# A change to a kernel

A Trainium2 kernel in raw Bass. Each change is traced through the code before it is run; then its result is given, and at the end why.

## The kernel

This version passes the check below.

~~~python
from contextlib import ExitStack
import concourse.bass as bass
from concourse import mybir
F32 = mybir.dt.float32
I32 = mybir.dt.int32
U8 = mybir.dt.uint8
ALU = mybir.AluOpType
ACT = mybir.ActivationFunctionType
P = 128
LATE_TABLES = (23, 24)
LATE = len(LATE_TABLES)
SLOTS = 4
BY_SYNC = [(0, 2), (0, 3)]
BY_SCALAR = [(0, 1)]
REGS = 32
ROWS_A_STEP = 4
PICK_TABLE = 12
PICK_FROM = 2
PICK_RING = 6
PICK_PIECE = 4
W1_CUTS = [0, 2, 8, 17, 26]
def build(nc, num, cat, tables, w_wide, b_wide, W1, b1, W2, b2, W3, b3, out):
    B, NUM = num.shape
    T, V, D = tables.shape
    H1, H2 = W2.shape
    CH = B // P
    KH = H1 // P
    K0 = NUM + 1
    BODY = T - LATE
    TILES = LATE * CH
    ROW = D * 4
    PER = V // P
    REST = V - PER * P
    BLOCKS = PER + 1
    PW = (CH - PICK_FROM) * P
    PC = PICK_FROM * P
    PIECES = PER // PICK_PIECE + 1
    assert 0 < REST <= P and PER % PICK_PIECE == 0
    assert LATE == 2 and B == CH * P and D == P and H2 == P and KH == 2 and T * CH <= P and W1_CUTS[-1] == T
    assert all(t == 0 for t, c in BY_SYNC + BY_SCALAR)
    OTHERS = [t for t in range(2, T) if t not in LATE_TABLES]
    HALVES = {t: [(t, lo, lo + CH // 2) for lo in range(0, CH, CH // 2)] for t in OTHERS}
    HALVES[PICK_TABLE].remove((PICK_TABLE, PICK_FROM, CH))
    PARTS = [(1, 0, CH)] + [part for t in OTHERS[:-4] for part in HALVES[t]] + [(0, 0, CH - 1)]
    PARTS += [part for t in OTHERS[-4:-2] for part in HALVES[t]] + [(0, CH - 1, CH)]
    PARTS += [part for t in OTHERS[-2:] for part in HALVES[t]]
    LAST = len(PARTS)
    assert sum(hi - lo for t, lo, hi in PARTS) == BODY * CH - (CH - PICK_FROM) and PARTS[0][1:] == (0, CH)
    PICK_PARTS = (4, LAST - 16)
    PICK_END = LAST - 15
    def blocks(i):
        lo, hi = PICK_PARTS
        return range((i - lo) * BLOCKS // (hi - lo), (i + 1 - lo) * BLOCKS // (hi - lo)) if lo <= i < hi else range(0)
    def rows_apart(t, c):
        return (t, c) in BY_SYNC + BY_SCALAR
    BODY_TILES = [(0, 0)] + [(t, c) for t, lo, hi in PARTS for c in range(lo, hi) if (t, c) != (0, 0) and not rows_apart(t, c)]
    def part_of(t, c):
        return next(i for i, (u, lo, hi) in enumerate(PARTS) if u == t and lo <= c < hi)
    def by_pool(i):
        t, lo, hi = PARTS[i]
        return sum(not rows_apart(t, c) for c in range(lo, hi))
    rows = tables.rearrange("t v d -> (t v) d")
    row_bytes = tables.bitcast(U8).rearrange("t v d -> t (v d)")
    ctx = ExitStack()
    with ctx:
        def sb(name, shape, dt=F32):
            return ctx.enter_context(nc.sbuf_tensor(name, shape, dt))
        def bank(name):
            return ctx.enter_context(nc.psum_tensor(name, [P, 512], F32))
        def sem(name):
            return ctx.enter_context(nc.semaphore(name))
        def chunk(c):
            return slice(c * P, (c + 1) * P)
        def late_turn(n):
            return turn[(LAST + n) % 2][:, 0:P]
        def total_of(c):
            return total[c % 2][:, 0:D]
        first_cat = sb("first_cat", [P, 1], I32)
        first_lim = sb("first_lim", [P, 1])
        first_neg = sb("first_neg", [P, 1])
        first_row = sb("first_row", [P, 1], I32)
        cat_sb = sb("cat_sb", [T * CH, P], I32)
        cat_lim = sb("cat_lim", [T * CH, P])
        cat_neg = sb("cat_neg", [T * CH, P])
        cat_row = sb("cat_row", [T * CH, P])
        cat_byte = sb("cat_byte", [T * CH, P], I32)
        base = sb("base", [P, T, CH], I32)
        row_idx = sb("row_idx", [P, T * CH], I32)
        ident = sb("ident", [P, P])
        w1 = sb("w1", [P, T, H1])
        w1_num = sb("w1_num", [NUM, H1])
        vec_rows = sb("vec_rows", [KH + 2, P])
        vec_cols = sb("vec_cols", [P, KH + 2])
        b1_col, b2_col, w3_col = vec_cols[:, 0:KH], vec_cols[:, KH:KH + 1], vec_cols[:, KH + 1:KH + 2]
        ones = sb("ones", [P, D])
        w3_wide = sb("w3_wide", [P, D])
        w_wide_sb = sb("w_wide_sb", [K0, 1])
        w2 = sb("w2", [P, KH, H2])
        b3_sb = sb("b3_sb", [P, 1])
        table_warm = sb("table_warm", [1, 1])
        num_sb = sb("num_sb", [P, CH, K0])
        num_t = sb("num_t", [K0, B])
        wide = sb("wide", [P, CH])
        emb = sb("emb", [P, T, CH, D])
        emb_t = sb("emb_t", [P, SLOTS, B])
        emb_sum = sb("emb_sum", [P, B])
        late_t = sb("late_t", [P, TILES, P])
        h1 = sb("h1", [P, KH, B])
        h2 = sb("h2", [H2, B])
        late_sum = sb("late_sum", [P, CH, D])
        y = sb("y", [P, CH, D])
        block_rows = sb("block_rows", [P, BLOCKS, D])
        pick_cat = sb("pick_cat", [P, PW], I32)
        pick_lim = sb("pick_lim", [P, PW])
        pick_neg = sb("pick_neg", [P, PW])
        pick_row = sb("pick_row", [P, PW])
        row_int = sb("row_int", [P, BLOCKS], I32)
        row_no = sb("row_no", [P, BLOCKS])
        hot = sb("hot", [P, PICK_RING, PW])
        pick_t = sb("pick_t", [P, PW])
        first_layer = [bank(f"first_layer{k}") for k in range(KH)]
        turn = [bank(f"turn{i}") for i in range(2)]
        mlp = [bank(f"mlp{i}") for i in range(2)]
        total = [bank(f"total{i}") for i in range(2)]
        idx_bank, num_bank = mlp
        pick_bank = total[0]
        wide_cols, vec_place = mlp[0][:, 0:CH], mlp[1][:, 0:KH + 2]
        first_loaded = sem("first_loaded")
        cat_loaded = sem("cat_loaded")
        num_loaded = sem("num_loaded")
        w1_num_loaded = sem("w1_num_loaded")
        small_loaded = sem("small_loaded")
        w1_loaded = [sem(f"w1_loaded{i}") for i in range(len(W1_CUTS) - 1)]
        ident_steps = sem("ident_steps")
        base_ready = sem("base_ready")
        ones_ready = sem("ones_ready")
        vecs_ready = sem("vecs_ready")
        w3_ready = sem("w3_ready")
        first_steps = sem("first_steps")
        cat_steps = sem("cat_steps")
        index_turned = sem("index_turned")
        rows_ready = sem("rows_ready")
        bytes_ready = sem("bytes_ready")
        fetched = {tile: sem(f"fetched{tile[0]}_{tile[1]}") for tile in BY_SYNC + BY_SCALAR}
        pick_cat_loaded = sem("pick_cat_loaded")
        blocks_loaded = [sem(f"blocks_loaded{i}") for i in range(PIECES)]
        row_int_ready = sem("row_int_ready")
        row_no_ready = sem("row_no_ready")
        pick_steps = sem("pick_steps")
        hot_ready = sem("hot_ready")
        hot_used = sem("hot_used")
        pick_copied = sem("pick_copied")
        pick_added = sem("pick_added")
        num_turned = sem("num_turned")
        num_copied = sem("num_copied")
        wide_done = sem("wide_done")
        vecs_turned = sem("vecs_turned")
        wide_ready = sem("wide_ready")
        gathered = [sem(f"gathered{t}_{lo}") for t, lo, hi in PARTS]
        turned = sem("turned")
        copied = sem("copied")
        added = sem("added")
        used = sem("used")
        late_gathered = [sem(f"late_gathered{n}") for n in range(TILES)]
        late_turned = sem("late_turned")
        late_copied = sem("late_copied")
        late_summed = sem("late_summed")
        h1_low_done = sem("h1_low_done")
        h1_high_done = sem("h1_high_done")
        h1_low_ready = sem("h1_low_ready")
        h1_high_ready = sem("h1_high_ready")
        h2_done = sem("h2_done")
        h2_ready = sem("h2_ready")
        final_done = sem("final_done")
        y_ready = sem("y_ready")
        stored = sem("stored")
        SMALL = 7
        def load_piece(eng, i):
            lo, hi = i * PICK_PIECE, (i + 1) * PICK_PIECE
            if hi <= PER:
                eng.dma_start(block_rows[:, lo:hi, :],
                              tables[PICK_TABLE, 0:PER * P, :].rearrange("(p j) d -> p j d", j=PER)[:, lo:hi, :]
                              ).then_inc(blocks_loaded[i], 16)
            else:
                eng.dma_start(block_rows[0:REST, PER, :], tables[PICK_TABLE, PER * P:V, :]).then_inc(blocks_loaded[i], 16)
        def load_places(eng, t, c, lo):
            regs = [eng.alloc_register(f"at{c}_{lo + i}") for i in range(REGS)]
            eng.load(regs, cat_byte[t * CH + c:t * CH + c + 1, lo:lo + REGS])
            return regs
        def fetch_row(eng, reg, t, c, b):
            at = eng.snap(reg, donate=True, min_val=0, max_val=(V - 1) * ROW)
            eng.dma_start(emb[b:b + 1, t, c, :].bitcast(U8), row_bytes[t:t + 1, bass.ds(at, ROW)]
                          ).then_inc(fetched[t, c], 16)
        block = ctx.enter_context(nc.Block())
        @block.sync
        def _(sp):
            with nc.allow_non_contiguous_dma(reason="one index for each partition"):
                sp.dma_start(first_cat[:, :], cat[0:1, 0:P].rearrange("a p -> p a")).then_inc(first_loaded, 16)
            for i, loaded in enumerate(w1_loaded):
                lo, hi = W1_CUTS[i], W1_CUTS[i + 1]
                sp.dma_start(w1[:, lo:hi, :], W1[NUM + lo * D:NUM + hi * D, :].rearrange("(t d) n -> d t n", d=D)
                             ).then_inc(loaded, 16)
            sp.wait_ge(bytes_ready, 1)
            for t, c in BY_SYNC:
                for lo in range(0, P, REGS):
                    regs = load_places(sp, t, c, lo)
                    for i in range(REGS):
                        fetch_row(sp, regs[i], t, c, lo + i)
                    del regs
            for c in range(CH):
                sp.wait_ge(y_ready, c + 1)
                sp.dma_start(out[chunk(c), :], y[:, c, :]).then_inc(stored, 16)
            sp.wait_ge(stored, 16 * CH)
        @block.gpsimd
        def _(gp):
            nc.gpsimd.memset(ident[:, :], 0.0).then_inc(ident_steps, 1)
            gp.wait_ge(ident_steps, 1)
            nc.gpsimd.affine_select(out=ident[:, :], in_=ident[:, :], compare_op=ALU.not_equal, fill=1.0,
                                    base=0, pattern=[[-1, P]], channel_multiplier=1).then_inc(ident_steps, 1)
            nc.gpsimd.iota(base[:, :, :], pattern=[[V, T], [0, CH]], base=0,
                           channel_multiplier=0).then_inc(base_ready, 1)
            nc.gpsimd.iota(row_int[:, 0:PER], pattern=[[1, PER]], base=0, channel_multiplier=PER
                           ).then_inc(row_int_ready, 1)
            nc.gpsimd.iota(row_int[:, PER:BLOCKS], pattern=[[1, 1]], base=PER * P, channel_multiplier=1
                           ).then_inc(row_int_ready, 1)
            def gather(t, c, index, landed):
                nc.gpsimd.indirect_dma_start(emb[:, t, c, :], None, rows, bass.IndirectOffsetOnAxis(ap=index, axis=0)
                                             ).then_inc(landed, 16)
            def column(t, c):
                return row_idx[:, t * CH + c:t * CH + c + 1]
            gp.wait_ge(first_steps, 3)
            gather(0, 0, first_row[:, :], gathered[part_of(0, 0)])
            gp.wait_ge(rows_ready, 1)
            for t, c in BODY_TILES[1:]:
                gather(t, c, column(t, c), gathered[part_of(t, c)])
            for n in range(TILES):
                c, g = divmod(n, LATE)
                gather(LATE_TABLES[g], c, column(LATE_TABLES[g], c), late_gathered[n])
        @block.tensor
        def _(pe):
            pe.wait_ge(ident_steps, 2)
            pe.wait_ge(cat_steps, 3)
            nc.tensor.transpose(idx_bank[:, 0:T * CH], cat_row[:, :],
                                ident[0:T * CH, 0:T * CH]).then_inc(index_turned, 1)
            pe.wait_ge(num_loaded, 16)
            pe.wait_ge(ones_ready, 1)
            for c in range(CH):
                mm = nc.tensor.transpose(num_bank[0:K0, chunk(c)], num_sb[:, c, :], ident[:, :])
            mm.then_inc(num_turned, 1)
            pe.wait_ge(num_copied, 1)
            pe.wait_ge(w1_num_loaded, 16)
            for k in range(KH):
                nc.tensor.matmul(first_layer[k][:, :], w1_num[:, chunk(k)], num_t[0:NUM, :], start=True, stop=True)
            pe.wait_ge(small_loaded, 16 * SMALL)
            for c in range(CH):
                mm = nc.tensor.matmul(wide_cols[:, c:c + 1], num_t[:, chunk(c)], w_wide_sb[:, :],
                                      start=True, stop=True)
            mm.then_inc(wide_done, 1)
            nc.tensor.transpose(vec_place, vec_rows[:, :],
                                ident[0:KH + 2, 0:KH + 2]).then_inc(vecs_turned, 1)
            def turn_part(i):
                t, lo, hi = PARTS[i]
                if by_pool(i):
                    pe.wait_ge(gathered[i], 16 * by_pool(i))
                if i >= 2:
                    pe.wait_ge(added, i - 1)
                for c in range(lo, hi):
                    if (t, c) in fetched:
                        pe.wait_ge(fetched[t, c], 16 * P)
                    mm = nc.tensor.transpose(turn[i % 2][:, chunk(c)], emb[:, t, c, :], ident[:, :])
                mm.then_inc(turned, 1)
            def wait_w1(t, seen=set()):
                part = max(i for i, lo in enumerate(W1_CUTS) if lo <= t)
                if part not in seen:
                    pe.wait_ge(w1_loaded[part], 16)
                    seen.add(part)
            def sum_part(i):
                t, lo, hi = PARTS[i]
                cols = slice(lo * P, hi * P)
                wait_w1(t)
                pe.wait_ge(copied, i + 1)
                for k in range(KH):
                    mm = nc.tensor.matmul(first_layer[k][:, cols], w1[:, t, chunk(k)], emb_t[:, i % SLOTS, cols],
                                          start=False, stop=False, skip_group_check=True)
                mm.then_inc(used, 1)
            def pick_block(j):
                if j % PICK_PIECE == 0:
                    pe.wait_ge(blocks_loaded[j // PICK_PIECE], 16)
                pe.wait_ge(hot_ready, j + 1)
                n = P if j < PER else REST
                mm = nc.tensor.matmul(pick_bank[:, 0:PW], block_rows[0:n, j, :], hot[0:n, j % PICK_RING, :],
                                      start=(j == 0), stop=(j == PER))
                mm.then_inc(hot_used, 1)
            def sum_picked():
                pe.wait_ge(pick_copied, 1)
                for k in range(KH):
                    nc.tensor.matmul(first_layer[k][:, PC:B], w1[:, PICK_TABLE, chunk(k)], pick_t[:, :],
                                     start=False, stop=False, skip_group_check=True)
            for i in range(LAST):
                turn_part(i)
                for j in blocks(i):
                    pick_block(j)
                sum_part(i)
                if i == PICK_END:
                    sum_picked()
            def turn_tile(n):
                c, g = divmod(n, LATE)
                pe.wait_ge(late_gathered[n], 16)
                if n < 2:
                    pe.wait_ge(added, LAST - 1 + n)
                else:
                    pe.wait_ge(late_copied, n - 1)
                nc.tensor.transpose(late_turn(n), emb[:, LATE_TABLES[g], c, :], ident[:, :]
                                    ).then_inc(late_turned, 1)
            def sum_tile(n):
                c, g = divmod(n, LATE)
                pe.wait_ge(late_copied, n + 1)
                for k, (done, ready) in enumerate([(h1_low_done, h1_low_ready), (h1_high_done, h1_high_ready)]):
                    if c >= 1 and g == 0:
                        pe.wait_ge(ready, c)
                    mm = nc.tensor.matmul(first_layer[k][:, chunk(c)], w1[:, LATE_TABLES[g], chunk(k)], late_t[:, n, :],
                                          start=False, stop=False, skip_group_check=True)
                    if g == LATE - 1:
                        mm.then_inc(done, 1)
            def begin_total(c):
                if c == 0:
                    pe.wait_ge(added, LAST)
                    pe.wait_ge(pick_added, 1)
                if c >= 2:
                    pe.wait_ge(y_ready, c - 1)
                nc.tensor.matmul(total_of(c), emb_sum[:, chunk(c)], ident[:, :],
                                 start=True, stop=False, skip_group_check=True)
            def add_late(c):
                pe.wait_ge(late_summed, c + 1)
                nc.tensor.matmul(total_of(c), ident[:, :], late_sum[:, c, :],
                                 start=False, stop=False, skip_group_check=True)
            def layer2(c):
                for k, ready in enumerate([h1_low_ready, h1_high_ready]):
                    pe.wait_ge(ready, c + 1)
                    mm = nc.tensor.matmul(mlp[c % 2][:, 0:P], w2[:, k, :], h1[:, k, chunk(c)],
                                          start=(k == 0), stop=(k == KH - 1))
                mm.then_inc(h2_done, 1)
            def layer3(c):
                pe.wait_ge(h2_ready, c + 1)
                if c == 0:
                    pe.wait_ge(w3_ready, 1)
                nc.tensor.matmul(total_of(c), h2[:, chunk(c)], w3_wide[:, :],
                                 start=False, stop=True, skip_group_check=True).then_inc(final_done, 1)
            for c in range(CH):
                n = c * LATE
                turn_tile(n)
                if c >= 1:
                    add_late(c - 1)
                    layer2(c - 1)
                sum_tile(n)
                turn_tile(n + 1)
                begin_total(c)
                if c >= 1:
                    layer3(c - 1)
                sum_tile(n + 1)
            add_late(CH - 1)
            layer2(CH - 1)
            layer3(CH - 1)
        @block.vector
        def _(dve):
            nc.vector.memset(num_sb[:, :, NUM:K0], 1.0).then_inc(ones_ready, 1)
            nc.vector.memset(ones[:, :], 1.0).then_inc(ones_ready, 1)
            dve.wait_ge(first_loaded, 16)
            nc.vector.tensor_scalar(first_lim[:, :], first_cat[:, :], float(-V), float(V - 1), ALU.max, ALU.min
                                    ).then_inc(first_steps, 1)
            dve.wait_ge(cat_loaded, 16)
            nc.vector.tensor_scalar(cat_lim[:, :], cat_sb[:, :], float(-V), float(V - 1), ALU.max, ALU.min
                                    ).then_inc(cat_steps, 1)
            dve.wait_ge(first_steps, 1)
            nc.vector.tensor_scalar(first_neg[:, :], first_lim[:, :], 0.0, float(V), ALU.is_lt, ALU.mult
                                    ).then_inc(first_steps, 1)
            dve.wait_ge(cat_steps, 1)
            nc.vector.tensor_scalar(cat_neg[:, :], cat_lim[:, :], 0.0, float(V), ALU.is_lt, ALU.mult
                                    ).then_inc(cat_steps, 1)
            dve.wait_ge(first_steps, 2)
            nc.vector.tensor_tensor(first_row[:, :], first_neg[:, :], first_lim[:, :], ALU.add
                                    ).then_inc(first_steps, 1)
            dve.wait_ge(cat_steps, 2)
            nc.vector.tensor_tensor(cat_row[:, :], cat_neg[:, :], cat_lim[:, :], ALU.add).then_inc(cat_steps, 1)
            dve.wait_ge(base_ready, 1)
            dve.wait_ge(index_turned, 1)
            nc.vector.tensor_tensor(row_idx[:, :], idx_bank[:, 0:T * CH], base[:, :, :].rearrange("p t c -> p (t c)"),
                                    ALU.add).then_inc(rows_ready, 1)
            nc.vector.tensor_scalar(cat_byte[:, :], cat_row[:, :], float(ROW), None, ALU.mult).then_inc(bytes_ready, 1)
            dve.wait_ge(num_turned, 1)
            nc.vector.tensor_copy(num_t[:, :], num_bank[0:K0, :]).then_inc(num_copied, 1)
            dve.wait_ge(wide_done, 1)
            dve.wait_ge(small_loaded, 16 * SMALL)
            nc.vector.tensor_scalar(wide[:, :], wide_cols, 0.0, b3_sb[:, 0:1], ALU.max, ALU.add
                                    ).then_inc(wide_ready, 1)
            dve.wait_ge(vecs_turned, 1)
            nc.vector.tensor_copy(vec_cols[:, :], vec_place).then_inc(vecs_ready, 1)
            dve.wait_ge(vecs_ready, 1)
            dve.wait_ge(ones_ready, 2)
            nc.vector.tensor_scalar(w3_wide[:, :], ones[:, :], w3_col, None, ALU.mult).then_inc(w3_ready, 1)
            dve.wait_ge(row_int_ready, 2)
            nc.vector.tensor_copy(row_no[:, :], row_int[:, :]).then_inc(row_no_ready, 1)
            dve.wait_ge(pick_cat_loaded, 16)
            nc.vector.tensor_scalar(pick_lim[:, :], pick_cat[:, :], float(-V), float(V - 1), ALU.max, ALU.min
                                    ).then_inc(pick_steps, 1)
            dve.wait_ge(pick_steps, 1)
            nc.vector.tensor_scalar(pick_neg[:, :], pick_lim[:, :], 0.0, float(V), ALU.is_lt, ALU.mult
                                    ).then_inc(pick_steps, 1)
            dve.wait_ge(pick_steps, 2)
            nc.vector.tensor_tensor(pick_row[:, :], pick_neg[:, :], pick_lim[:, :], ALU.add).then_inc(pick_steps, 1)
            dve.wait_ge(pick_steps, 3)
            dve.wait_ge(row_no_ready, 1)
            def hot_block(j):
                if j >= PICK_RING:
                    dve.wait_ge(hot_used, j - PICK_RING + 1)
                nc.vector.tensor_scalar(hot[:, j % PICK_RING, :], pick_row[:, :], row_no[:, j:j + 1], None, ALU.is_equal
                                        ).then_inc(hot_ready, 1)
            for j in blocks(PICK_PARTS[0]):
                hot_block(j)
            for i, (_, lo, hi) in enumerate(PARTS):
                cols = slice(lo * P, hi * P)
                dve.wait_ge(copied, i + 1)
                if i == 0:
                    nc.vector.tensor_copy(emb_sum[:, :], turn[0][:, :]).then_inc(added, 1)
                else:
                    dve.wait_ge(added, i)
                    if i > PICK_END:
                        dve.wait_ge(pick_added, 1)
                    nc.vector.tensor_tensor(emb_sum[:, cols], turn[i % 2][:, cols], emb_sum[:, cols], ALU.add
                                            ).then_inc(added, 1)
                if i >= PICK_PARTS[0]:
                    for j in blocks(i + 1):
                        hot_block(j)
                if i == PICK_END:
                    dve.wait_ge(pick_copied, 1)
                    dve.wait_ge(added, i + 1)
                    nc.vector.tensor_tensor(emb_sum[:, PC:B], pick_bank[:, 0:PW], emb_sum[:, PC:B], ALU.add
                                            ).then_inc(pick_added, 1)
            def relu_h1_high(c):
                dve.wait_ge(h1_high_done, c + 1)
                nc.vector.tensor_scalar(h1[:, 1, chunk(c)], first_layer[1][:, chunk(c)], b1_col[:, 1:2], 0.0,
                                        ALU.add, ALU.max).then_inc(h1_high_ready, 1)
            def relu_h2(c):
                dve.wait_ge(h2_done, c + 1)
                nc.vector.tensor_scalar(h2[:, chunk(c)], mlp[c % 2][:, 0:P], b2_col, 0.0, ALU.add, ALU.max
                                        ).then_inc(h2_ready, 1)
            def sum_late(c):
                for n in range(c * LATE, (c + 1) * LATE):
                    dve.wait_ge(late_gathered[n], 16)
                nc.vector.tensor_tensor(late_sum[:, c, :], emb[:, LATE_TABLES[0], c, :], emb[:, LATE_TABLES[1], c, :], ALU.add
                                        ).then_inc(late_summed, 1)
            for c in range(CH):
                sum_late(c)
                relu_h1_high(c)
                relu_h2(c)
        @block.scalar
        def _(act):
            act.dma_start(cat_sb[:, :], cat.rearrange("t (c p) -> (t c) p", p=P)).then_inc(cat_loaded, 16)
            act.wait_ge(ones_ready, 1)
            act.dma_start(num_sb[:, :, 0:NUM], num.rearrange("(c p) k -> p c k", p=P)).then_inc(num_loaded, 16)
            act.dma_start(w1_num[:, :], W1[0:NUM, :]).then_inc(w1_num_loaded, 16)
            act.dma_start(w_wide_sb[0:NUM, :], w_wide).then_inc(small_loaded, 16)
            act.dma_start(w_wide_sb[NUM:K0, :], b_wide.unsqueeze(0)).then_inc(small_loaded, 16)
            act.dma_start(b3_sb[:, :], b3.partition_broadcast(P)).then_inc(small_loaded, 16)
            act.dma_start(vec_rows[0:KH, :], b1.rearrange("(k p) -> k p", p=P)).then_inc(small_loaded, 16)
            act.dma_start(vec_rows[KH:KH + 1, :], b2.unsqueeze(0)).then_inc(small_loaded, 16)
            act.dma_start(vec_rows[KH + 1:KH + 2, :], W3.rearrange("p a -> a p")).then_inc(small_loaded, 16)
            act.dma_start(w2[:, :, :], W2.rearrange("(k p) n -> p k n", p=P)).then_inc(small_loaded, 16)
            act.dma_start(pick_cat[:, :], cat[PICK_TABLE, PC:B].partition_broadcast(P)).then_inc(pick_cat_loaded, 16)
            act.wait_ge(ident_steps, 2)
            nc.scalar.activation(table_warm[:, :], ident[0:1, 0:1], ACT.Sigmoid)
            act.wait_ge(bytes_ready, 1)
            places = [(t, c, b) for t, c in BY_SCALAR for b in range(P)]
            regs = []
            for i, (_, lo, hi) in enumerate(PARTS):
                cols = slice(lo * P, hi * P)
                act.wait_ge(turned, i + 1)
                if i >= SLOTS:
                    act.wait_ge(used, i - SLOTS + 1)
                nc.scalar.copy(emb_t[:, i % SLOTS, cols], turn[i % 2][:, cols]).then_inc(copied, 1)
                if i == PICK_PARTS[1] - 1:
                    act.wait_ge(hot_used, BLOCKS)
                    nc.scalar.copy(pick_t[:, :], pick_bank[:, 0:PW]).then_inc(pick_copied, 1)
                if i < PIECES:
                    load_piece(act, i)
                for t, c, b in places[i * ROWS_A_STEP:(i + 1) * ROWS_A_STEP]:
                    if b % REGS == 0:
                        regs = load_places(act, t, c, b)
                    fetch_row(act, regs.pop(0), t, c, b)
            def copy_tile(n):
                act.wait_ge(late_turned, n + 1)
                nc.scalar.copy(late_t[:, n, :], late_turn(n)).then_inc(late_copied, 1)
            def relu_h1_low(c):
                act.wait_ge(h1_low_done, c + 1)
                nc.scalar.activation(h1[:, 0, chunk(c)], first_layer[0][:, chunk(c)], ACT.Relu,
                                     bias=b1_col[:, 0:1]).then_inc(h1_low_ready, 1)
            def squash(c):
                act.wait_ge(final_done, c + 1)
                nc.scalar.activation(y[:, c, :], total_of(c), ACT.Sigmoid,
                                     bias=wide[:, c:c + 1]).then_inc(y_ready, 1)
            act.wait_ge(vecs_ready, 1)
            act.wait_ge(wide_ready, 1)
            for c in range(CH):
                copy_tile(c * LATE)
                copy_tile(c * LATE + 1)
                if c >= 1:
                    squash(c - 1)
                relu_h1_low(c)
            squash(CH - 1)
_NAMES = ["r_numerical", "r_cat_features", "L0_rec_tables", "L0_rec_w_wide", "L0_rec_b_wide", "L0_rec_W1",
          "L0_rec_b1", "L0_rec_W2", "L0_rec_b2", "L0_rec_W3", "L0_rec_b3"]
def kernel(**inputs):
    import numpy as np
    import concourse.bacc as bacc
    from concourse import mybir
    from concourse.bass_utils import run_bass_kernel_spmd
    nc = bacc.Bacc("TRN2", target_bir_lowering=False, num_devices=1)
    arrays, args = {}, []
    for name in _NAMES:
        a = np.ascontiguousarray(inputs[name])
        arrays[f"in_{name}"] = a
        args.append(nc.dram_tensor(f"in_{name}", a.shape, mybir.dt.from_np(a.dtype), kind="ExternalInput").ap())
    shape = (inputs["r_numerical"].shape[0], inputs["L0_rec_tables"].shape[2])
    args.append(nc.dram_tensor("out", shape, mybir.dt.float32, kind="ExternalOutput").ap())
    build(nc, *args)
    result = run_bass_kernel_spmd(nc, [arrays], core_ids=[0])
    return result.results[0]["out"]
~~~

## The check

Each version is built for the chip and then run in the instruction-level simulator with its race detector on. The run must end, and the outputs must be finite and agree with the reference within bounds. A version can fail by a data race, a semaphore race, a deadlock, NaN or inf, wrong values, a read of memory that it has not written, or a refusal by the build. The simulator fills memory that was never written with NaN and refuses most reads of bytes that still belong to an earlier tile. The race detector takes semaphore waits and drains, with what follows from them, as order. Queue order serves between TensorE's matmuls and transposes, except in the row-tile case below; on another engine it does not order a compute instruction's write after an earlier compute instruction's read, whatever the distance. It also counts as data races, when nothing orders them, two engines on one PSUM bank and 32-partition quadrant, reads included; two matmuls from different row tiles of one tiling mode into one bank and quadrant; and two Pool instructions in which different Q7 cores both read or both write the same 16 partitions, the cores being counted from each operand's start partition. A wait on an engine's compute instruction covers its earlier compute instructions. Most reads of SBUF or PSUM bytes last written under another tensor's name are refused, padding included.

## Change 1, to the kernel above

~~~diff
--- before.py
+++ after.py
@@ -9,13 +9,13 @@
 P = 128
 LATE_TABLES = (23, 24)
 LATE = len(LATE_TABLES)
-SLOTS = 4
+SLOTS = 6
 BY_SYNC = [(0, 2), (0, 3)]
 BY_SCALAR = [(0, 1)]
 REGS = 32
 ROWS_A_STEP = 4
 PICK_TABLE = 12
-PICK_FROM = 2
+PICK_HALF = 1
 PICK_RING = 6
 PICK_PIECE = 4
 W1_CUTS = [0, 2, 8, 17, 26]
@@ -32,33 +32,34 @@
     PER = V // P
     REST = V - PER * P
     BLOCKS = PER + 1
-    PW = (CH - PICK_FROM) * P
-    PC = PICK_FROM * P
+    HALF = CH // 2
+    HW = HALF * P
     PIECES = PER // PICK_PIECE + 1
     assert 0 < REST <= P and PER % PICK_PIECE == 0
     assert LATE == 2 and B == CH * P and D == P and H2 == P and KH == 2 and T * CH <= P and W1_CUTS[-1] == T
     assert all(t == 0 for t, c in BY_SYNC + BY_SCALAR)
-    OTHERS = [t for t in range(2, T) if t not in LATE_TABLES]
-    HALVES = {t: [(t, lo, lo + CH // 2) for lo in range(0, CH, CH // 2)] for t in OTHERS}
-    HALVES[PICK_TABLE].remove((PICK_TABLE, PICK_FROM, CH))
-    PARTS = [(1, 0, CH)] + [part for t in OTHERS[:-4] for part in HALVES[t]] + [(0, 0, CH - 1)]
-    PARTS += [part for t in OTHERS[-4:-2] for part in HALVES[t]] + [(0, CH - 1, CH)]
-    PARTS += [part for t in OTHERS[-2:] for part in HALVES[t]]
+    OTHERS = [t for t in range(1, T) if t not in LATE_TABLES]
+    PARTS = [(t, q) for t in OTHERS[:-4] for q in range(2)] + [(0, 0)]
+    PARTS += [(t, q) for t in OTHERS[-4:-2] for q in range(2)] + [(0, 1)]
+    PARTS += [(t, q) for t in OTHERS[-2:] for q in range(2)]
+    PARTS.remove((PICK_TABLE, PICK_HALF))
     LAST = len(PARTS)
-    assert sum(hi - lo for t, lo, hi in PARTS) == BODY * CH - (CH - PICK_FROM) and PARTS[0][1:] == (0, CH)
+    assert HALF == 2 and LAST == BODY * 2 - 1 and PARTS[0][1] == 0 and PARTS[1][1] == 1
     PICK_PARTS = (4, LAST - 16)
     PICK_END = LAST - 15
+    def tiles(i):
+        t, q = PARTS[i]
+        return [(t, q + 2 * j) for j in range(HALF)]
     def blocks(i):
         lo, hi = PICK_PARTS
         return range((i - lo) * BLOCKS // (hi - lo), (i + 1 - lo) * BLOCKS // (hi - lo)) if lo <= i < hi else range(0)
     def rows_apart(t, c):
         return (t, c) in BY_SYNC + BY_SCALAR
-    BODY_TILES = [(0, 0)] + [(t, c) for t, lo, hi in PARTS for c in range(lo, hi) if (t, c) != (0, 0) and not rows_apart(t, c)]
+    BODY_TILES = [(0, 0)] + [tile for i in range(LAST) for tile in tiles(i) if tile != (0, 0) and not rows_apart(*tile)]
     def part_of(t, c):
-        return next(i for i, (u, lo, hi) in enumerate(PARTS) if u == t and lo <= c < hi)
+        return PARTS.index((t, c % 2))
     def by_pool(i):
-        t, lo, hi = PARTS[i]
-        return sum(not rows_apart(t, c) for c in range(lo, hi))
+        return sum(not rows_apart(t, c) for t, c in tiles(i))
     rows = tables.rearrange("t v d -> (t v) d")
     row_bytes = tables.bitcast(U8).rearrange("t v d -> t (v d)")
     ctx = ExitStack()
@@ -75,6 +76,12 @@
             return turn[(LAST + n) % 2][:, 0:P]
         def total_of(c):
             return total[c % 2][:, 0:D]
+        def first_half(k, q):
+            return first_layer[q][:, k * HW:(k + 1) * HW]
+        def first_chunk(k, c):
+            return first_layer[c % 2][:, k * HW + c // 2 * P:k * HW + (c // 2 + 1) * P]
+        def sum_chunk(c):
+            return emb_sum[:, c % 2, chunk(c // 2)]
         first_cat = sb("first_cat", [P, 1], I32)
         first_lim = sb("first_lim", [P, 1])
         first_neg = sb("first_neg", [P, 1])
@@ -102,23 +109,23 @@
         num_t = sb("num_t", [K0, B])
         wide = sb("wide", [P, CH])
         emb = sb("emb", [P, T, CH, D])
-        emb_t = sb("emb_t", [P, SLOTS, B])
-        emb_sum = sb("emb_sum", [P, B])
+        emb_t = sb("emb_t", [P, SLOTS, HW])
+        emb_sum = sb("emb_sum", [P, 2, HW])
         late_t = sb("late_t", [P, TILES, P])
         h1 = sb("h1", [P, KH, B])
         h2 = sb("h2", [H2, B])
         late_sum = sb("late_sum", [P, CH, D])
         y = sb("y", [P, CH, D])
         block_rows = sb("block_rows", [P, BLOCKS, D])
-        pick_cat = sb("pick_cat", [P, PW], I32)
-        pick_lim = sb("pick_lim", [P, PW])
-        pick_neg = sb("pick_neg", [P, PW])
-        pick_row = sb("pick_row", [P, PW])
+        pick_cat = sb("pick_cat", [P, HW], I32)
+        pick_lim = sb("pick_lim", [P, HW])
+        pick_neg = sb("pick_neg", [P, HW])
+        pick_row = sb("pick_row", [P, HW])
         row_int = sb("row_int", [P, BLOCKS], I32)
         row_no = sb("row_no", [P, BLOCKS])
-        hot = sb("hot", [P, PICK_RING, PW])
-        pick_t = sb("pick_t", [P, PW])
-        first_layer = [bank(f"first_layer{k}") for k in range(KH)]
+        hot = sb("hot", [P, PICK_RING, HW])
+        pick_t = sb("pick_t", [P, HW])
+        first_layer = [bank(f"first_layer{q}") for q in range(2)]
         turn = [bank(f"turn{i}") for i in range(2)]
         mlp = [bank(f"mlp{i}") for i in range(2)]
         total = [bank(f"total{i}") for i in range(2)]
@@ -156,7 +163,7 @@
         wide_done = sem("wide_done")
         vecs_turned = sem("vecs_turned")
         wide_ready = sem("wide_ready")
-        gathered = [sem(f"gathered{t}_{lo}") for t, lo, hi in PARTS]
+        gathered = [sem(f"gathered{t}_{q}") for t, q in PARTS]
         turned = sem("turned")
         copied = sem("copied")
         added = sem("added")
@@ -249,8 +256,11 @@
             mm.then_inc(num_turned, 1)
             pe.wait_ge(num_copied, 1)
             pe.wait_ge(w1_num_loaded, 16)
-            for k in range(KH):
-                nc.tensor.matmul(first_layer[k][:, :], w1_num[:, chunk(k)], num_t[0:NUM, :], start=True, stop=True)
+            for q in range(2):
+                cols = num_t[0:NUM, :].rearrange("n (j q p) -> n q j p", j=HALF, q=2)[:, q, :, :]
+                for k in range(KH):
+                    nc.tensor.matmul(first_half(k, q), w1_num[:, chunk(k)], cols, start=(k == 0), stop=(k == KH - 1),
+                                     skip_group_check=True)
             pe.wait_ge(small_loaded, 16 * SMALL)
             for c in range(CH):
                 mm = nc.tensor.matmul(wide_cols[:, c:c + 1], num_t[:, chunk(c)], w_wide_sb[:, :],
@@ -259,15 +269,14 @@
             nc.tensor.transpose(vec_place, vec_rows[:, :],
                                 ident[0:KH + 2, 0:KH + 2]).then_inc(vecs_turned, 1)
             def turn_part(i):
-                t, lo, hi = PARTS[i]
                 if by_pool(i):
                     pe.wait_ge(gathered[i], 16 * by_pool(i))
                 if i >= 2:
                     pe.wait_ge(added, i - 1)
-                for c in range(lo, hi):
+                for j, (t, c) in enumerate(tiles(i)):
                     if (t, c) in fetched:
                         pe.wait_ge(fetched[t, c], 16 * P)
-                    mm = nc.tensor.transpose(turn[i % 2][:, chunk(c)], emb[:, t, c, :], ident[:, :])
+                    mm = nc.tensor.transpose(turn[i % 2][:, chunk(j)], emb[:, t, c, :], ident[:, :])
                 mm.then_inc(turned, 1)
             def wait_w1(t, seen=set()):
                 part = max(i for i, lo in enumerate(W1_CUTS) if lo <= t)
@@ -275,12 +284,11 @@
                     pe.wait_ge(w1_loaded[part], 16)
                     seen.add(part)
             def sum_part(i):
-                t, lo, hi = PARTS[i]
-                cols = slice(lo * P, hi * P)
+                t, q = PARTS[i]
                 wait_w1(t)
                 pe.wait_ge(copied, i + 1)
                 for k in range(KH):
-                    mm = nc.tensor.matmul(first_layer[k][:, cols], w1[:, t, chunk(k)], emb_t[:, i % SLOTS, cols],
+                    mm = nc.tensor.matmul(first_half(k, q), w1[:, t, chunk(k)], emb_t[:, i % SLOTS, :],
                                           start=False, stop=False, skip_group_check=True)
                 mm.then_inc(used, 1)
             def pick_block(j):
@@ -288,19 +296,22 @@
                     pe.wait_ge(blocks_loaded[j // PICK_PIECE], 16)
                 pe.wait_ge(hot_ready, j + 1)
                 n = P if j < PER else REST
-                mm = nc.tensor.matmul(pick_bank[:, 0:PW], block_rows[0:n, j, :], hot[0:n, j % PICK_RING, :],
+                mm = nc.tensor.matmul(pick_bank[:, 0:HW], block_rows[0:n, j, :], hot[0:n, j % PICK_RING, :],
                                       start=(j == 0), stop=(j == PER))
                 mm.then_inc(hot_used, 1)
             def sum_picked():
                 pe.wait_ge(pick_copied, 1)
                 for k in range(KH):
-                    nc.tensor.matmul(first_layer[k][:, PC:B], w1[:, PICK_TABLE, chunk(k)], pick_t[:, :],
+                    nc.tensor.matmul(first_half(k, PICK_HALF), w1[:, PICK_TABLE, chunk(k)], pick_t[:, :],
                                      start=False, stop=False, skip_group_check=True)
+            turn_part(0)
             for i in range(LAST):
-                turn_part(i)
+                if i + 1 < LAST:
+                    turn_part(i + 1)
                 for j in blocks(i):
                     pick_block(j)
-                sum_part(i)
+                if i + 1 < LAST:
+                    sum_part(i)
                 if i == PICK_END:
                     sum_picked()
             def turn_tile(n):
@@ -315,10 +326,8 @@
             def sum_tile(n):
                 c, g = divmod(n, LATE)
                 pe.wait_ge(late_copied, n + 1)
-                for k, (done, ready) in enumerate([(h1_low_done, h1_low_ready), (h1_high_done, h1_high_ready)]):
-                    if c >= 1 and g == 0:
-                        pe.wait_ge(ready, c)
-                    mm = nc.tensor.matmul(first_layer[k][:, chunk(c)], w1[:, LATE_TABLES[g], chunk(k)], late_t[:, n, :],
+                for k, done in enumerate([h1_low_done, h1_high_done]):
+                    mm = nc.tensor.matmul(first_chunk(k, c), w1[:, LATE_TABLES[g], chunk(k)], late_t[:, n, :],
                                           start=False, stop=False, skip_group_check=True)
                     if g == LATE - 1:
                         mm.then_inc(done, 1)
@@ -328,7 +337,7 @@
                     pe.wait_ge(pick_added, 1)
                 if c >= 2:
                     pe.wait_ge(y_ready, c - 1)
-                nc.tensor.matmul(total_of(c), emb_sum[:, chunk(c)], ident[:, :],
+                nc.tensor.matmul(total_of(c), sum_chunk(c), ident[:, :],
                                  start=True, stop=False, skip_group_check=True)
             def add_late(c):
                 pe.wait_ge(late_summed, c + 1)
@@ -346,18 +355,21 @@
                     pe.wait_ge(w3_ready, 1)
                 nc.tensor.matmul(total_of(c), h2[:, chunk(c)], w3_wide[:, :],
                                  start=False, stop=True, skip_group_check=True).then_inc(final_done, 1)
+            turn_tile(0)
+            sum_part(LAST - 1)
             for c in range(CH):
                 n = c * LATE
-                turn_tile(n)
+                turn_tile(n + 1)
+                sum_tile(n)
                 if c >= 1:
+                    layer2(c - 1)
                     add_late(c - 1)
-                    layer2(c - 1)
-                sum_tile(n)
-                turn_tile(n + 1)
+                if c + 1 < CH:
+                    turn_tile(n + 2)
                 begin_total(c)
+                sum_tile(n + 1)
                 if c >= 1:
                     layer3(c - 1)
-                sum_tile(n + 1)
             add_late(CH - 1)
             layer2(CH - 1)
             layer3(CH - 1)
@@ -368,18 +380,16 @@
             dve.wait_ge(first_loaded, 16)
             nc.vector.tensor_scalar(first_lim[:, :], first_cat[:, :], float(-V), float(V - 1), ALU.max, ALU.min
                                     ).then_inc(first_steps, 1)
+            nc.vector.tensor_scalar(first_neg[:, :], first_cat[:, :], 0.0, float(V), ALU.is_lt, ALU.mult
+                                    ).then_inc(first_steps, 1)
+            dve.wait_ge(first_steps, 2)
+            nc.vector.tensor_tensor(first_row[:, :], first_neg[:, :], first_lim[:, :], ALU.add
+                                    ).then_inc(first_steps, 1)
             dve.wait_ge(cat_loaded, 16)
             nc.vector.tensor_scalar(cat_lim[:, :], cat_sb[:, :], float(-V), float(V - 1), ALU.max, ALU.min
                                     ).then_inc(cat_steps, 1)
-            dve.wait_ge(first_steps, 1)
-            nc.vector.tensor_scalar(first_neg[:, :], first_lim[:, :], 0.0, float(V), ALU.is_lt, ALU.mult
-                                    ).then_inc(first_steps, 1)
-            dve.wait_ge(cat_steps, 1)
-            nc.vector.tensor_scalar(cat_neg[:, :], cat_lim[:, :], 0.0, float(V), ALU.is_lt, ALU.mult
+            nc.vector.tensor_scalar(cat_neg[:, :], cat_sb[:, :], 0.0, float(V), ALU.is_lt, ALU.mult
                                     ).then_inc(cat_steps, 1)
-            dve.wait_ge(first_steps, 2)
-            nc.vector.tensor_tensor(first_row[:, :], first_neg[:, :], first_lim[:, :], ALU.add
-                                    ).then_inc(first_steps, 1)
             dve.wait_ge(cat_steps, 2)
             nc.vector.tensor_tensor(cat_row[:, :], cat_neg[:, :], cat_lim[:, :], ALU.add).then_inc(cat_steps, 1)
             dve.wait_ge(base_ready, 1)
@@ -400,7 +410,7 @@
             nc.vector.tensor_scalar(w3_wide[:, :], ones[:, :], w3_col, None, ALU.mult).then_inc(w3_ready, 1)
             dve.wait_ge(row_int_ready, 2)
             nc.vector.tensor_copy(row_no[:, :], row_int[:, :]).then_inc(row_no_ready, 1)
-            dve.wait_ge(pick_cat_loaded, 16)
+            dve.wait_ge(pick_cat_loaded, 16 * HALF)
             nc.vector.tensor_scalar(pick_lim[:, :], pick_cat[:, :], float(-V), float(V - 1), ALU.max, ALU.min
                                     ).then_inc(pick_steps, 1)
             dve.wait_ge(pick_steps, 1)
@@ -417,16 +427,15 @@
                                         ).then_inc(hot_ready, 1)
             for j in blocks(PICK_PARTS[0]):
                 hot_block(j)
-            for i, (_, lo, hi) in enumerate(PARTS):
-                cols = slice(lo * P, hi * P)
+            for i, (_, q) in enumerate(PARTS):
                 dve.wait_ge(copied, i + 1)
-                if i == 0:
-                    nc.vector.tensor_copy(emb_sum[:, :], turn[0][:, :]).then_inc(added, 1)
+                if i < 2:
+                    nc.vector.tensor_copy(emb_sum[:, q, :], turn[i][:, 0:HW]).then_inc(added, 1)
                 else:
                     dve.wait_ge(added, i)
                     if i > PICK_END:
                         dve.wait_ge(pick_added, 1)
-                    nc.vector.tensor_tensor(emb_sum[:, cols], turn[i % 2][:, cols], emb_sum[:, cols], ALU.add
+                    nc.vector.tensor_tensor(emb_sum[:, q, :], turn[i % 2][:, 0:HW], emb_sum[:, q, :], ALU.add
                                             ).then_inc(added, 1)
                 if i >= PICK_PARTS[0]:
                     for j in blocks(i + 1):
@@ -434,11 +443,11 @@
                 if i == PICK_END:
                     dve.wait_ge(pick_copied, 1)
                     dve.wait_ge(added, i + 1)
-                    nc.vector.tensor_tensor(emb_sum[:, PC:B], pick_bank[:, 0:PW], emb_sum[:, PC:B], ALU.add
+                    nc.vector.tensor_tensor(emb_sum[:, PICK_HALF, :], pick_bank[:, 0:HW], emb_sum[:, PICK_HALF, :], ALU.add
                                             ).then_inc(pick_added, 1)
             def relu_h1_high(c):
                 dve.wait_ge(h1_high_done, c + 1)
-                nc.vector.tensor_scalar(h1[:, 1, chunk(c)], first_layer[1][:, chunk(c)], b1_col[:, 1:2], 0.0,
+                nc.vector.tensor_scalar(h1[:, 1, chunk(c)], first_chunk(1, c), b1_col[:, 1:2], 0.0,
                                         ALU.add, ALU.max).then_inc(h1_high_ready, 1)
             def relu_h2(c):
                 dve.wait_ge(h2_done, c + 1)
@@ -466,21 +475,23 @@
             act.dma_start(vec_rows[KH:KH + 1, :], b2.unsqueeze(0)).then_inc(small_loaded, 16)
             act.dma_start(vec_rows[KH + 1:KH + 2, :], W3.rearrange("p a -> a p")).then_inc(small_loaded, 16)
             act.dma_start(w2[:, :, :], W2.rearrange("(k p) n -> p k n", p=P)).then_inc(small_loaded, 16)
-            act.dma_start(pick_cat[:, :], cat[PICK_TABLE, PC:B].partition_broadcast(P)).then_inc(pick_cat_loaded, 16)
+            for j in range(HALF):
+                c = PICK_HALF + 2 * j
+                act.dma_start(pick_cat[:, chunk(j)], cat[PICK_TABLE, chunk(c)].partition_broadcast(P)
+                              ).then_inc(pick_cat_loaded, 16)
             act.wait_ge(ident_steps, 2)
             nc.scalar.activation(table_warm[:, :], ident[0:1, 0:1], ACT.Sigmoid)
             act.wait_ge(bytes_ready, 1)
             places = [(t, c, b) for t, c in BY_SCALAR for b in range(P)]
             regs = []
-            for i, (_, lo, hi) in enumerate(PARTS):
-                cols = slice(lo * P, hi * P)
+            for i in range(LAST):
                 act.wait_ge(turned, i + 1)
                 if i >= SLOTS:
                     act.wait_ge(used, i - SLOTS + 1)
-                nc.scalar.copy(emb_t[:, i % SLOTS, cols], turn[i % 2][:, cols]).then_inc(copied, 1)
+                nc.scalar.copy(emb_t[:, i % SLOTS, :], turn[i % 2][:, 0:HW]).then_inc(copied, 1)
                 if i == PICK_PARTS[1] - 1:
                     act.wait_ge(hot_used, BLOCKS)
-                    nc.scalar.copy(pick_t[:, :], pick_bank[:, 0:PW]).then_inc(pick_copied, 1)
+                    nc.scalar.copy(pick_t[:, :], pick_bank[:, 0:HW]).then_inc(pick_copied, 1)
                 if i < PIECES:
                     load_piece(act, i)
                 for t, c, b in places[i * ROWS_A_STEP:(i + 1) * ROWS_A_STEP]:
@@ -492,7 +503,7 @@
                 nc.scalar.copy(late_t[:, n, :], late_turn(n)).then_inc(late_copied, 1)
             def relu_h1_low(c):
                 act.wait_ge(h1_low_done, c + 1)
-                nc.scalar.activation(h1[:, 0, chunk(c)], first_layer[0][:, chunk(c)], ACT.Relu,
+                nc.scalar.activation(h1[:, 0, chunk(c)], first_chunk(0, c), ACT.Relu,
                                      bias=b1_col[:, 0:1]).then_inc(h1_low_ready, 1)
             def squash(c):
                 act.wait_ge(final_done, c + 1)
~~~

### Trace

1. The hunks, in order.
- Constants: `SLOTS` 4→6; `PICK_FROM` becomes `PICK_HALF = 1`.
- `PARTS` becomes (table, parity) pairs; new `HALF`, `HW`, `tiles`; `BODY_TILES`, `part_of`, `by_pool` follow.
- New views `first_half`, `first_chunk`, `sum_chunk`.
- `emb_t` [P,6,HW], `emb_sum` [P,2,HW], pick buffers of width HW; `first_layer` banks indexed by parity q instead of k.
- `gathered` names.
- Numeric matmuls: two per bank, `start=(k == 0)`.
- `turn_part` writes `chunk(j)`; `sum_part` and `sum_picked` write `first_half`.
- PE body loop turns one part ahead.
- `sum_tile` writes `first_chunk` and loses its waits on `h1_low_ready` and `h1_high_ready`.
- `begin_total` reads `sum_chunk`; the PE tail is reordered.
- DVE index prologue reordered; `pick_cat_loaded` awaited at 32; `emb_sum` updates by parity.
- Both h1 relus read `first_chunk`; two `pick_cat` DMAs; ACT copies `0:HW`.

2. Numbers. The asserts give T = 26, HALF = 2, HW = 256, and CH = 4 when the chunks split evenly. `OTHERS` is 1..22 and 25, so 23 tables. The first 19 tables give 38 parts, less (12,1), so 37. Part 37 is (0,0), parts 38–41 are tables 20 and 21, part 42 is (0,1), and parts 43–46 are tables 22 and 25. LAST = 47 = 24·2−1, so the assert holds. `PICK_PARTS` = (4,31) and `PICK_END` = 32. Part 37 has tiles (0,0),(0,2) with `by_pool` 1. Part 42 has tiles (0,1),(0,3) with `by_pool` 0, both awaited through `fetched`. V is not printed, so BLOCKS has no number. There are 47 gathered semaphores, one more than before. SBUF shrinks: `emb_t` goes from 8 KiB to 6 KiB.

3. DVE prologue. `first_neg` and `cat_neg` now read the raw int32 tiles after `first_loaded` 16 and `cat_loaded` 16. Clamping to [−V, V−1] keeps the sign, so `is_lt 0` gives the same mask. Each add waits for its steps semaphore at 2, which needs both producers. The semaphores still end at 3, as Pool and PE expect. `pick_cat_loaded` 32 is the full count of two DMAs, holding chunks 1 and 3, which matches `tiles` for q = 1.

4. Numeric matmuls. Does k = 1 without `start` add onto stale data? The Trainium skill, "PSUM — Partial Sum Buffer", states that a first matmul clears the written-bits of the whole bank on the quadrants it writes, and that a later matmul overwrites where bits are clear. k = 0 clears the bank and writes 0:256; k = 1 overwrites 256:512. The moving view for q covers chunks q and q+2, 256 columns with a contiguous inner 128. That agrees with `first_chunk(k, c)` at column k·256 + (c//2)·128 of bank c%2.

5. Body loop, turn banks. `turn_part(2)` writes `turn[0]` after `added` ≥ 1. That is DVE's copy of part 0, which itself waited for `copied` ≥ 1, so both readers are done. `turn_part(21)` waits for `added` 20, the add of part 19, the last reader of `turn[1]`. `turn_part(46)` waits for `added` 45. ACT and DVE are kept apart on a turn bank by `dve.wait_ge(copied, i + 1)`. `emb_t` slot i%6 is reused after `used` ≥ i−5, and `sum_part` increments in part order. Parts 0 and 1 initialise `emb_sum[:, 0]` and `emb_sum[:, 1]`; part 2 waits for `added` 2, which covers both.

6. Can turning ahead deadlock? In PE trip i, `turn_part(i+1)` needs DVE add i−1. Before that add DVE makes the hot blocks of `blocks(i-1)`, which PE consumed in trip i−1. `blocks(4)` is made before any add, so it must fit the ring of 6; with 27 parts instead of 26 it is no larger than before. At i = 30 ACT waits for `hot_used` = BLOCKS after copy 30. PE trip 30 needs only add 29 for `turn_part(31)` and for the hot tiles of `blocks(30)`, so it finishes. `sum_picked` in trip 32 finds `pick_copied` set. Rows of (0,1) are fetched in ACT trips 0–31, ahead of part 42. No cycle forms.

7. Tail, turn banks. `turn_tile(0)` uses `turn[1]` and waits for `added` 46, the add of part 45, which read `turn[1]`. `turn_tile(1)` uses `turn[0]` after `added` 47. `turn_tile(2)` waits for `late_copied` 1, `turn_tile(7)` for 6. Each is the copy of tile n−2 from the same bank. `sum_part(46)` is issued once, after `turn_tile(0)`, behind `copied` 47.

8. Tail, progress. For c = 0 PE runs turn 1, sum 0, turn 2, begin 0, sum 1. ACT runs copy 0, copy 1, relu low 0, copy 2, copy 3, squash 0. For c = 1, `sum_tile(2)` needs copy 2, which follows relu low 0, already released by sum 1. `layer3(0)` feeds squash 0, and `begin_total(2)` waits for `y_ready` 1. Every wait can be met.

9. The removed waits. Is a write for chunk c+2 ordered after the relus of chunk c in the same bank? `sum_tile(4)` writes bank 0 in trip c = 2, after `layer2(0)` in trip c = 1, which waited for both ready semaphores at 1. `sum_tile(6)` follows `layer2(1)` in the same way. `sum_tile(2)` writes bank 1 while the chunk-0 relus read bank 0. That direction is closed by `pe.wait_ge(ready, c + 1)`.

10. Both k in one bank. In `sum_tile(1)` the k = 0 matmul writes `first_layer[0][:, 0:128]` and increments `h1_low_done` to 1. The k = 1 matmul then writes `first_layer[0][:, 256:384]` and increments `h1_high_done`. ACT runs `act.wait_ge(h1_low_done, c + 1)` and reads `first_chunk(0, c)`, bank 0, columns 0:128, all 128 partitions. Does any ACT wait cover the k = 1 matmul? Its earlier waits in the tail are `late_turned` 1 and 2, `vecs_ready` and `wide_ready`, all on instructions issued before `sum_tile(1)`. A wait covers an engine's earlier instructions, and the k = 1 matmul is later. On the PE side, the last wait before that matmul is `late_copied` 2, which precedes the relu on ACT. Previously k = 1 went to the other bank. The same skill page states that two engines on one bank and quadrant collide even at disjoint columns, and the check counts this as a race. The PE write and the ACT read of bank 0 are unordered.

11. A second pair. `relu_h1_high(0)` on DVE waits for `late_gathered` and `h1_high_done` 1, then reads bank 0, columns 256:384. No wait on `h1_low_ready` stands on DVE, and none on `h1_high_ready` on ACT. Two engines read one bank unordered, which the check also counts. Both pairs repeat for c = 1, 2, 3.

12. Remaining places. `begin_total(0)` restarts `total[0]`, the pick bank, after `pick_added` 1, which follows `pick_copied`. `sum_chunk(3)` is `emb_sum[:, 1, 128:256]`, the place of tile j = 1 of parity 1. `add_late(c-1)` falls between `begin_total(c-1)` and `layer3(c-1)`. `layer2(2)` reuses `mlp[0]` after `layer3(0)` waited for `h2_ready` 1.

13. Weighing. The asserts, indices, prologue and body loop close, and no deadlock was found. The missing order of step 10 holds on every schedule and is met at `relu_h1_low(0)`, with the ACT/DVE pair of step 11 next to it. The forecast is a data race on the PSUM bank `first_layer0`.

Verdict before the run: it fails with a data race (chance of passing: 4 in 100).

### Result

The version failed with a data race.

~~~text
PsumBankConflict: PSUM bank conflict (core 0): Activation READ(first_layer0) and the earlier PE WRITE(first_layer0) both use PSUM bank 0, partitions 0-31, and nothing orders them: the earlier instruction is PE instruction #261 and engine Activation is only synchronized with PE instructions through #260.
Prior Instruction I-1127 :  PE Matmult out=[dt.float32@first_layer0_set+256:[[512, 128], [1, 128]]] in=[dt.float32@late_t_set+128:[[1024, 128], [1, 128]], dt.float32@w1_set+6272:[[6656, 128], [1, 128]]] start_tensor_calc=False stop_tensor_calc=False tile_size=(128, 128) tile_position=(0, 0)  update:S[h1_high_done]++1
Current Instruction I-1820 : ACT Activation wait:S[h1_low_done]>=1 out=[dt.float32@h1_set:[[1024, 128], [1, 128]]] in=[dt.float32@first_layer0_set:[[512, 128], [1, 128]], dt.float32@vec_cols_set:[[4, 128], [1, 1]], 1, 0] func=ActivationFunctionType.Relu  update:S[h1_low_ready]++1
~~~

## Trying a fix

Step 10 found this: PE instruction #261 is the k = 1 `sum_tile(1)` matmul incrementing `h1_high_done`; Activation's `h1_low_done` >= 1 reaches only #260. Step 11's DVE pair needs order too. Waiting for `h1_high_ready` before the low relu supplies both.

~~~diff
--- before.py
+++ after.py
@@ -504,4 +504,5 @@
             def relu_h1_low(c):
                 act.wait_ge(h1_low_done, c + 1)
+                act.wait_ge(h1_high_ready, c + 1)
                 nc.scalar.activation(h1[:, 0, chunk(c)], first_chunk(0, c), ACT.Relu,
                                      bias=b1_col[:, 0:1]).then_inc(h1_low_ready, 1)
~~~

DVE's high relu waits for `h1_high_done`, so ACT's new wait covers both PE matmuls and the DVE read for every c. `layer2(c)` still closes the bank before chunk c + 2. The new edge could deadlock, but `relu_h1_high(c)` needs only `sum_tile(2c + 1)`, `sum_late(c)` and `relu_h2(c - 1)`, none behind the low relu of c. A fault that the first stop hid, perhaps in the reordered tail, remains the main risk; a pass is likely. Chance of passing: 90 in 100.

The patched version passed the check.

The run confirms that the one wait is enough: PE, DVE and ACT now take the bank in turn, with no deadlock and outputs within bounds. The patch cures the fault; the patched version was not run on a chip. It gives up any overlap of the low relu with the high relu of the same chunk. Two waits would also order the bank: `h1_high_done` on ACT and `h1_low_ready` on DVE. No run tested the ACT/DVE pair alone.

## Why change 1 failed

What decides is the bank and the quadrant, not the columns. The check counts two unordered engines there as a data race. The Trainium skill, "PSUM — Partial Sum Buffer", states that such accesses collide even at disjoint columns, raise an error status and mostly give the reader wrong data. A chip would be harmed whenever the two accesses overlap (not run). In the passing kernel `first_layer[k]` gave each k its own bank, which protected the same wait.

The trace in hindsight. Step 10 decided it, and its pair is the one the first run reported. Step 2's counts hold: LAST = 47, `PICK_PARTS` (4,31), 47 gathered semaphores against 46. Step 6 rested on the unprinted V for the size of `blocks(4)` and closed by comparison with the passing kernel; the patched version ran to the end, so neither the body loop nor the tail deadlocks. The ACT/DVE pair of step 11 follows from the code, for every c, but no run reported it, and the repair orders it as well. Step 11 is false where it says that both pairs repeat for c = 1, 2, 3: the PE/ACT pair is open for c = 0 only. From c = 1 on, `squash(c - 1)` stands on ACT before `relu_h1_low(c)` and waits for `final_done` at c, which `layer3(c - 1)` increments after PE has issued `sum_tile(2c + 1)`, so that wait covers the k = 1 matmul of chunk c. The values behind steps 3, 4 and 12 were compared with the reference only in the patched version, where they agreed.

To carry over. When a change packs outputs that had separate PSUM banks into one bank, check that every TensorE write to that bank and quadrant, not only the write of the reader's own columns, is ordered before or after each read there, and that readers on different engines are ordered with each other.
